# Dedicated ending for the last unit of a two-slot raw-Bass retention pipeline, with the last full iteration reordered on the compute engines

A Trainium2 kernel in raw Bass, reviewed for correctness before it was run.

## The reference

~~~python
import numpy as np
import jax
import jax.numpy as jnp
def _softmax(x, axis=-1):
    return jax.nn.softmax(x, axis=axis)
def _gelu(x):
    return jax.nn.gelu(x, approximate=True)
def _silu(x):
    return jax.nn.silu(x)
def _sigmoid(x):
    return jax.nn.sigmoid(x)
def _layernorm(x, axis=-1, eps=1e-05):
    m = jnp.mean(x, axis=axis, keepdims=True)
    v = jnp.var(x, axis=axis, keepdims=True)
    return (x - m) / jnp.sqrt(v + eps)
def _scatter_add(tgt, idx, src, axis=0):
    return tgt.at[idx].add(src)
def _segment_sum(src, seg, n):
    return jax.ops.segment_sum(src, seg, n)
kernel_name = 'mk_prb_d1_jaxref_r8_a51bbe'
def setup_inputs(seed: int=0):
    np.random.seed(seed)
    _w = jnp.asarray
    def _L0_attn_setup():
        import jax, jax.numpy as jnp
        import numpy as np
        L, H, D_MODEL, FFN = (2, 8, 128, 512)
        HD = D_MODEL // H
        SCALE_BASE = 64
        EPS = 1e-05
        def _layernorm(x, w, b):
            mu = x.mean(-1, keepdims=True)
            var = ((x - mu) ** 2).mean(-1, keepdims=True)
            return (x - mu) * jax.lax.rsqrt(var + EPS) * w + b
        def _groupnorm(y, w, b):
            B, S, _ = y.shape
            yg = y.reshape(B, S, H, HD)
            mu = yg.mean(-1, keepdims=True)
            var = ((yg - mu) ** 2).mean(-1, keepdims=True)
            yn = ((yg - mu) * jax.lax.rsqrt(var + EPS)).reshape(B, S, H * HD)
            return yn * w + b
        def _xpos_tables(S):
            scale_vec = (np.arange(0, HD, 2) + 0.4 * HD) / (1.4 * HD)
            power = (np.arange(S, dtype=np.float64) / SCALE_BASE)[:, None]
            scale = scale_vec[None, :] ** power
            half = HD // 2
            inv_freq = 1.0 / 10000.0 ** (np.arange(half, dtype=np.float64) / half)
            ang = np.arange(S, dtype=np.float64)[:, None] * inv_freq[None, :]
            sin, cos = (np.sin(ang), np.cos(ang))
            dup = lambda m: jnp.asarray(np.repeat(m, 2, axis=-1).astype(np.float32))
            return (dup(sin * scale), dup(cos * scale), dup(sin / scale), dup(cos / scale))
        def _rotate_every_two(x):
            x1, x2 = (x[..., ::2], x[..., 1::2])
            return jnp.stack((-x2, x1), axis=-1).reshape(x.shape)
        def _decay_mask(S):
            gammas = 1.0 - np.exp(np.linspace(np.log(1.0 / 32), np.log(1.0 / 64), H))
            n = np.arange(S)[:, None]
            m = np.arange(S)[None, :]
            diff = (n - m).astype(np.float64)
            D = np.where(n >= m, gammas[:, None, None] ** diff[None], 0.0)
            return jnp.asarray(D.astype(np.float32))
        key = jax.random.key(seed)
        ks = jax.random.split(key, 8)
        B, S = (2, 256)
        rn = lambda k, shape, s: jax.random.normal(k, shape, dtype=jnp.float32) * s
        return {'X': rn(ks[0], (B, S, D_MODEL), 1.0), 'ln1_w': jnp.ones((L, D_MODEL), jnp.float32), 'ln1_b': jnp.zeros((L, D_MODEL), jnp.float32), 'ln2_w': jnp.ones((L, D_MODEL), jnp.float32), 'ln2_b': jnp.zeros((L, D_MODEL), jnp.float32), 'WQ': rn(ks[1], (L, H, D_MODEL, HD), 1.0 / D_MODEL), 'WK': rn(ks[2], (L, H, D_MODEL, HD), 1.0 / D_MODEL), 'WV': rn(ks[3], (L, H, D_MODEL, HD), 1.0 / D_MODEL), 'gn_w': jnp.ones((L, D_MODEL), jnp.float32), 'gn_b': jnp.zeros((L, D_MODEL), jnp.float32), 'WG': rn(ks[4], (L, D_MODEL, D_MODEL), 1.0 / D_MODEL), 'WO': rn(ks[5], (L, D_MODEL, D_MODEL), 1.0 / D_MODEL), 'ffn_w1': rn(ks[6], (L, D_MODEL, FFN), 1.0 / np.sqrt(D_MODEL)), 'ffn_b1': jnp.zeros((L, FFN), jnp.float32), 'ffn_w2': rn(ks[7], (L, FFN, D_MODEL), 1.0 / np.sqrt(FFN)), 'ffn_b2': jnp.zeros((L, D_MODEL), jnp.float32)}
    _L0_attn_in = _L0_attn_setup()
    def _L0_ffn_setup():
        import jax, jax.numpy as jnp
        import numpy as np
        DIM = 128
        HIDDEN = 384
        SCALE = 1.0 / 127.0
        def _dequant(w_int, dtype):
            return w_int.astype(dtype) * jnp.asarray(SCALE, dtype)
        key = jax.random.key(seed)
        k_x, k_g, k_u, k_d = jax.random.split(key, 4)
        x = jax.random.normal(k_x, (4, 256, DIM), dtype=jnp.float32)
        w_gate = jax.random.randint(k_g, (HIDDEN, DIM), -127, 128, dtype=jnp.int32)
        w_up = jax.random.randint(k_u, (HIDDEN, DIM), -127, 128, dtype=jnp.int32)
        w_down = jax.random.randint(k_d, (DIM, HIDDEN), -127, 128, dtype=jnp.int32)
        return {'x': x, 'w_gate': w_gate, 'w_up': w_up, 'w_down': w_down}
    _L0_ffn_in = _L0_ffn_setup()
    _d = {'L0_attn_X': _L0_attn_in['X'], 'L0_attn_ln1_w': _L0_attn_in['ln1_w'], 'L0_attn_ln1_b': _L0_attn_in['ln1_b'], 'L0_attn_ln2_w': _L0_attn_in['ln2_w'], 'L0_attn_ln2_b': _L0_attn_in['ln2_b'], 'L0_attn_WQ': _L0_attn_in['WQ'], 'L0_attn_WK': _L0_attn_in['WK'], 'L0_attn_WV': _L0_attn_in['WV'], 'L0_attn_gn_w': _L0_attn_in['gn_w'], 'L0_attn_gn_b': _L0_attn_in['gn_b'], 'L0_attn_WG': _L0_attn_in['WG'], 'L0_attn_WO': _L0_attn_in['WO'], 'L0_attn_ffn_w1': _L0_attn_in['ffn_w1'], 'L0_attn_ffn_b1': _L0_attn_in['ffn_b1'], 'L0_attn_ffn_w2': _L0_attn_in['ffn_w2'], 'L0_attn_ffn_b2': _L0_attn_in['ffn_b2'], 'L0_ffn_w_gate': _L0_ffn_in['w_gate'], 'L0_ffn_w_up': _L0_ffn_in['w_up'], 'L0_ffn_w_down': _L0_ffn_in['w_down']}
    _x0 = _d['L0_attn_X']
    _d['L0_attn_X'] = jax.random.normal(jax.random.fold_in(jax.random.key(seed), 1), (8, 256, 128), dtype=_x0.dtype)
    del _x0
    return _d
def reference(L0_attn_X, L0_attn_ln1_w, L0_attn_ln1_b, L0_attn_ln2_w, L0_attn_ln2_b, L0_attn_WQ, L0_attn_WK, L0_attn_WV, L0_attn_gn_w, L0_attn_gn_b, L0_attn_WG, L0_attn_WO, L0_attn_ffn_w1, L0_attn_ffn_b1, L0_attn_ffn_w2, L0_attn_ffn_b2, L0_ffn_w_gate, L0_ffn_w_up, L0_ffn_w_down):
    def _L0_attn_ref(X, ln1_w, ln1_b, ln2_w, ln2_b, WQ, WK, WV, gn_w, gn_b, WG, WO, ffn_w1, ffn_b1, ffn_w2, ffn_b2):
        import jax, jax.numpy as jnp
        import numpy as np
        L, H, D_MODEL, FFN = (2, 8, 128, 512)
        HD = D_MODEL // H
        SCALE_BASE = 64
        EPS = 1e-05
        def _layernorm(x, w, b):
            mu = x.mean(-1, keepdims=True)
            var = ((x - mu) ** 2).mean(-1, keepdims=True)
            return (x - mu) * jax.lax.rsqrt(var + EPS) * w + b
        def _groupnorm(y, w, b):
            B, S, _ = y.shape
            yg = y.reshape(B, S, H, HD)
            mu = yg.mean(-1, keepdims=True)
            var = ((yg - mu) ** 2).mean(-1, keepdims=True)
            yn = ((yg - mu) * jax.lax.rsqrt(var + EPS)).reshape(B, S, H * HD)
            return yn * w + b
        def _xpos_tables(S):
            scale_vec = (np.arange(0, HD, 2) + 0.4 * HD) / (1.4 * HD)
            power = (np.arange(S, dtype=np.float64) / SCALE_BASE)[:, None]
            scale = scale_vec[None, :] ** power
            half = HD // 2
            inv_freq = 1.0 / 10000.0 ** (np.arange(half, dtype=np.float64) / half)
            ang = np.arange(S, dtype=np.float64)[:, None] * inv_freq[None, :]
            sin, cos = (np.sin(ang), np.cos(ang))
            dup = lambda m: jnp.asarray(np.repeat(m, 2, axis=-1).astype(np.float32))
            return (dup(sin * scale), dup(cos * scale), dup(sin / scale), dup(cos / scale))
        def _rotate_every_two(x):
            x1, x2 = (x[..., ::2], x[..., 1::2])
            return jnp.stack((-x2, x1), axis=-1).reshape(x.shape)
        def _decay_mask(S):
            gammas = 1.0 - np.exp(np.linspace(np.log(1.0 / 32), np.log(1.0 / 64), H))
            n = np.arange(S)[:, None]
            m = np.arange(S)[None, :]
            diff = (n - m).astype(np.float64)
            D = np.where(n >= m, gammas[:, None, None] ** diff[None], 0.0)
            return jnp.asarray(D.astype(np.float32))
        B, S, _ = X.shape
        sinq, cosq, sink, cosk = _xpos_tables(S)
        Dm = _decay_mask(S)
        for i in range(L):
            Xn = _layernorm(X, ln1_w[i], ln1_b[i])
            Q = jnp.einsum('bsd,hdk->bhsk', Xn, WQ[i])
            K = jnp.einsum('bsd,hdk->bhsk', Xn, WK[i])
            V = jnp.einsum('bsd,hdk->bhsk', Xn, WV[i])
            Q = Q * cosq + _rotate_every_two(Q) * sinq
            K = K * cosk + _rotate_every_two(K) * sink
            scores = jnp.einsum('bhsk,bhtk->bhst', Q, K) * Dm[None]
            Yh = jnp.einsum('bhst,bhtk->bhsk', scores, V)
            Y = Yh.transpose(0, 2, 1, 3).reshape(B, S, H * HD)
            Y = _groupnorm(Y, gn_w[i], gn_b[i])
            G = jax.nn.silu(Xn @ WG[i])
            Y = G * Y @ WO[i] + X
            Yn = _layernorm(Y, ln2_w[i], ln2_b[i])
            X = jax.nn.silu(Yn @ ffn_w1[i] + ffn_b1[i]) @ ffn_w2[i] + ffn_b2[i] + Y
        return X
    def _L0_ffn_ref(x, w_gate, w_up, w_down):
        import jax, jax.numpy as jnp
        import numpy as np
        DIM = 128
        HIDDEN = 384
        SCALE = 1.0 / 127.0
        def _dequant(w_int, dtype):
            return w_int.astype(dtype) * jnp.asarray(SCALE, dtype)
        wg = _dequant(w_gate, x.dtype)
        wu = _dequant(w_up, x.dtype)
        wd = _dequant(w_down, x.dtype)
        gate = jnp.einsum('bsd,hd->bsh', x, wg)
        up = jnp.einsum('bsd,hd->bsh', x, wu)
        h = jax.nn.silu(gate) * up
        return jnp.einsum('bsh,dh->bsd', h, wd)
    x = L0_attn_X
    xn = _layernorm(x, axis=-1)
    x = x + _L0_attn_ref(xn, L0_attn_ln1_w, L0_attn_ln1_b, L0_attn_ln2_w, L0_attn_ln2_b, L0_attn_WQ, L0_attn_WK, L0_attn_WV, L0_attn_gn_w, L0_attn_gn_b, L0_attn_WG, L0_attn_WO, L0_attn_ffn_w1, L0_attn_ffn_b1, L0_attn_ffn_w2, L0_attn_ffn_b2) + _L0_ffn_ref(xn, L0_ffn_w_gate, L0_ffn_w_up, L0_ffn_w_down)
    return x
_drawn_inputs = setup_inputs
def setup_inputs(seed=0):
    import zlib
    import numpy as np
    out = dict(_drawn_inputs(seed))
    spreads = {'L0_attn_ln1_w': (1.0, 0.6),
     'L0_attn_ln1_b': (0.0, 0.8),
     'L0_attn_ln2_w': (1.0, 0.6),
     'L0_attn_ln2_b': (0.0, 0.8),
     'L0_attn_gn_w': (1.0, 0.6),
     'L0_attn_gn_b': (0.0, 0.8),
     'L0_attn_ffn_b1': (0.0, 2.0),
     'L0_attn_ffn_b2': (0.0, 2.0)}
    factors = {'L0_attn_WQ': 8.0,
     'L0_attn_WK': 8.0,
     'L0_attn_WV': 8.0,
     'L0_attn_WG': 8.0,
     'L0_attn_WO': 8.0,
     'L0_attn_ffn_w1': 8.0,
     'L0_attn_ffn_w2': 8.0}
    for name, (base, spread) in spreads.items():
        noise = np.random.default_rng([zlib.crc32(name.encode()), seed]).standard_normal(out[name].shape)
        drawn = base * np.exp(spread * noise) if base else spread * noise
        out[name] = jnp.asarray(drawn.astype(out[name].dtype))
    for name, factor in factors.items():
        out[name] = (out[name] * factor).astype(out[name].dtype)
    return out
~~~

## The kernel before

This version passed the check below.

Parts that the change does not touch are left out, as marked.

~~~python
from contextlib import ExitStack
import numpy as np
import concourse.bass as bass
from concourse import mybir
F32 = mybir.dt.float32
I32 = mybir.dt.int32
ALU = mybir.AluOpType
ACT = mybir.ActivationFunctionType
AX_X = mybir.AxisListType.X
P = 128
B, S, D = 8, 256, 128
L, H = 2, 8
HD = D // H
FFN = 512
HID = 384
T = S // P
G = 4
NF = FFN // P
NS = HID // P
EPS = 1e-5
QSCALE = float(np.float32(1.0 / 127.0))
SLOTS = 2
N = B * L // SLOTS
LOOP_START, LOOP_END = 2, N - 2
LN1W, LN1B, LN2W, LN2B, GNB, B1 = 0, L, 2 * L, 3 * L, 4 * L, 5 * L
NVEC = 5 * L + L * NF
def constants():
# ... lines 28 to 32 left out
    sign = np.tile([-1.0, 1.0], half)
# ... lines 34 to 50 left out
IDENT, CAUSAL, SAMEHEAD, HEADMEAN, EVENODD = 0, P, 2 * P, 3 * P, 3 * P + H
NMASK = 3 * P + H + 2
def retention_kernel(nc, x, ln1_w, ln1_b, ln2_w, ln2_b, WQ, WK, WV, gn_w, gn_b, WG, WO,
# ... lines 54 to 56 left out
    with ctx:
        def sb(name, shape, dt=F32):
            return ctx.enter_context(nc.sbuf_tensor(name, shape, dt))
        def sem(name):
            return ctx.enter_context(nc.semaphore(name))
# ... lines 62 to 119 left out
        SC = ctx.enter_context(nc.psum_tensor("SC", [P, G, 512], F32))
        A = [ctx.enter_context(nc.psum_tensor(f"A{p}", [P, 512], F32)) for p in range(SLOTS)]
        F = [ctx.enter_context(nc.psum_tensor(f"F{k}", [P, 512], F32)) for k in range(2)]
# ... lines 123 to 140 left out
        scores_copied, scores_pool = sem2("scores_copied"), sem2("scores_pool")
        yb_ready, y_turned, y2T_ready, ffn2_done, layer_ready = (
            sem2(n) for n in ("yb_ready", "y_turned", "y2T_ready", "ffn2_done", "layer_ready"))
        ffn1_done = [[sem(f"ffn1_done{p}_{k}") for k in range(2)] for p in range(SLOTS)]
        h_ready = [[sem(f"h_ready{p}_{k}") for k in range(2)] for p in range(SLOTS)]
        xn_kept, s_turned, snT_ready, down_done, side_ready, ybx_ready, stored = (
            sem(n) for n in ("xn_kept", "s_turned", "snT_ready", "down_done", "side_ready", "ybx_ready", "stored"))
# ... lines 148 to 150 left out
        def on(n):
            return not isinstance(n, int) or 0 <= n < N
        def unit(p, n):
            if isinstance(n, int) and n == 0:
# ... lines 155 to 158 left out
        def in_layer(p, n, layer):
            return on(n) and unit(p, n)[0] == layer
        def wait(eng, s, value):
            if isinstance(value, int):
                if value > 0:
                    eng.wait_ge(s, value)
            else:
                eng.wait_ge(s, value)
        def passed(eng, s, n):
            wait(eng, s, n + 1)
        def bank_free(eng, *users):
            for s, n in users:
                if on(n):
                    passed(eng, s, n)
                    return
        def fresh(i):
            return isinstance(i, int) and i in (1, N - 1)
        def last_front(i):
            return isinstance(i, int) and i == N - 1
        def side_of(i):
            return unit(0, i)[1] if in_layer(0, i, 0) else -1
        def output_taken(p, n):
            if not on(n):
                return None, -1
            s, j = unit(p, n)
            return layer_ready[s], j
        def run(eng, iteration):
            for i in range(LOOP_START):
                iteration(i)
            with eng.Fori(LOOP_START, LOOP_END) as i:
                iteration(i)
            for i in range(LOOP_END, N + 1):
                iteration(i)
        col = lambda k: vcol[:, k:k + 1]
        ident = msk[:, IDENT:IDENT + P]
        vp_flat = [v[:, :, :, :, :].rearrange("p t g a k -> p t g (a k)") for v in vpad]
        def v_heads(p, t):
            v = vpad[p][:, t, :, :, :]
            return v[:, :, 0::3, :]
        SIDE_BANK = [1, 0, 0]
        FFN_BANK = [1, 0]
        MASK_ORDER = [(2, 3, 0), (0, 1, 2)]
        MASK_LAST = [1, 3]
        def tiles_of(buf, j):
            return buf[:, bass.ds(j * T, T), :]
        def tile_of(buf, j):
            return lambda t: buf[:, bass.ds(j * T + t, 1), :].rearrange("p a d -> p (a d)")
        block = ctx.enter_context(nc.Block())
        @block.sync
        def _(sp):
            x_v = x.rearrange("b (t p) d -> p (b t) d", p=P)
            sp.dma_start(xall[:, 0:T, :], x_v[:, 0:T, :]).then_inc(ld_x0, 16)
            sp.dma_start(msk[:, :], masks).then_inc(ld_msk, 16)
            for v, row in ((ln1_w, LN1W), (ln1_b, LN1B), (ln2_w, LN2W)):
                sp.dma_start(vrow[row:row + L, :], v).then_inc(ld_vec, 16)
            sp.dma_start(vrow[B1:B1 + L * NF, :], ffn_b1.rearrange("l (n p) -> (l n) p", p=P)).then_inc(ld_vec, 16)
            sp.dma_start(qint[2][:, :, :], w_down.rearrange("p (n q) -> p n q", n=NS)).then_inc(ld_qdown, 16)
            sp.dma_start(rot[:, :, :, :], rotation.rearrange("p (c t n) -> p c t n", c=2, t=T)).then_inc(ld_rot, 16)
            for s in range(L):
                sp.dma_start(gw[s][:, :], gn_w[s:s + 1, :].partition_broadcast(T * H)).then_inc(ld_gw[s], 16)
            for k, W in enumerate((WQ, WK, WV)):
                sp.dma_start(wqkv[1][:, k, :, :], W[1].rearrange("h d k -> d h k")).then_inc(ld_qkv[1], 16)
            o_v = out.rearrange("b (t p) d -> p (b t) d", p=P)
            def iteration(i):
                for p in range(SLOTS):
                    if not in_layer(p, i - 1, L - 1):
                        continue
                    j = unit(p, i - 1)[1]
                    passed(sp, layer_ready[L - 1], j)
                    sp.dma_start(o_v[:, bass.ds(j * T, T), :], tiles_of(xall, j)).then_inc(stored, 16)
            run(sp, iteration)
            sp.wait_ge(stored, 16 * B)
        @block.scalar
        def _(act):
            for k, W in enumerate((WQ, WK, WV)):
                act.dma_start(wqkv[0][:, k, :, :], W[0].rearrange("h d k -> d h k")).then_inc(ld_qkv[0], 16)
            for v, row in ((ln2_b, LN2B), (gn_b, GNB)):
                act.dma_start(vrow[row:row + L, :], v).then_inc(ld_vec, 16)
            act.dma_start(wg[0][:, :], WG[0]).then_inc(ld_wg[0], 16)
            act.dma_start(xall[:, T:, :], x.rearrange("b (t p) d -> p (b t) d", p=P)[:, T:, :]).then_inc(ld_x, 16)
            def x_affine(p, n):
                s, _ = unit(p, n)
                passed(act, x_turned[p], n)
                wait(act, g_done[p], n)
                nc.scalar.activation(xT[p][:, :], F[0][:, 0:S], ACT.Identity, bias=col(LN1B + s),
                                     scale=col(LN1W + s)).then_inc(xT_ready[p], 1)
            def keep_xn(j):
                passed(act, ln_done[0], j)
                nc.scalar.activation(tiles_of(lin[0], j), xn[:, :, :], ACT.Copy).then_inc(xn_kept, 1)
# ... lines 248 to 258 left out
            def qk_evacuate(p, n):
# ... lines 260 to 265 left out
                k.then_inc(qkT_ready[p], 1)
            def scores_copy(p, n):
                passed(act, scores_done[p], n)
                wait(act, scores_pool[p], n)
                nc.scalar.activation(scraw[p][:, :, :], SC[:, MASK_LAST[p], :].rearrange("p (a n) -> p a n", n=P),
                                     ACT.Copy).then_inc(scores_copied[p], 1)
            def y_evacuate(p, n):
                passed(act, y_done[p], n)
                wait(act, ys_ready[p], n)
                nc.scalar.activation(yT[p][:, :], A[p][:, 0:S], ACT.Copy).then_inc(yT_ready[p], 1)
                wait(act, gvar_done[p], n)
                nc.scalar.activation(ysq[p][:, :], A[p][:, 0:S], ACT.Square).then_inc(ysq_ready[p], 1)
            def y_affine(p, n):
                s, _ = unit(p, n)
                passed(act, y_turned[p], n)
                wait(act, ffn1_done[p][1], n)
                nc.scalar.activation(y2T[p][:, :], F[1][:, 0:S], ACT.Identity, bias=col(LN2B + s),
                                     scale=col(LN2W + s)).then_inc(y2T_ready[p], 1)
            def ffn_silu(p, k, n):
                s, _ = unit(p, n)
                wait(act, ffn2_done[p], n)
                passed(act, ffn1_done[p][k], n)
                for r in range(2):
                    f = 2 * k + r
                    h = nc.scalar.activation(hT[p][:, f, :], F[FFN_BANK[k]][:, r * S:(r + 1) * S], ACT.Silu,
                                             bias=col(B1 + s * NF + f))
                h.then_inc(h_ready[p][k], 1)
            def side_input(j):
                passed(act, s_turned, j)
# ... lines 295 to 300 left out
            def iteration(i):
# ... lines 302 to 309 left out
                if first:
                    side_silu(0, j)
                if on(j) and not first:
                    keep_xn(j)
                if on(j):
                    side_silu(1, j)
                if on(i - 1):
                    y_evacuate(1, i - 1)
                if on(j) and not first:
                    side_silu(2, j)
                if on(i - 1):
                    y_affine(0, i - 1)
                if on(i):
                    values(0, i)
                    qk_evacuate(0, i)
                if on(i - 1):
                    ffn_silu(0, 0, i - 1)
                    ffn_silu(0, 1, i - 1)
                if on(i):
                    if fresh(i):
                        scores_copy(0, i)
                        x_affine(1, i)
                    else:
                        x_affine(1, i)
                        if first:
                            side_silu(2, j)
                        scores_copy(0, i)
                    gate(1, i)
                    y_evacuate(0, i)
                if on(i - 1) and not last_front(i):
                    y_affine(1, i - 1)
                if first:
                    keep_xn(1)
                    side_input(1)
                    side_silu(0, 1)
                    side_silu(1, 1)
                if on(i):
                    values(1, i)
                    qk_evacuate(1, i)
                if last_front(i):
                    y_affine(1, i - 1)
                if on(i - 1):
                    ffn_silu(1, 0, i - 1)
                    ffn_silu(1, 1, i - 1)
                if first:
                    side_silu(2, 1)
                if on(i + 1):
                    x_affine(0, i + 1)
                if on(side_of(i + 1)):
                    side_input(side_of(i + 1))
                if on(i):
                    scores_copy(1, i)
            act.wait_ge(half_ready, 1)
            nc.scalar.activation(act_warm[:, :], half[:, 0:1], ACT.Silu)
            act.wait_ge(vec_ready, 1)
            act.wait_ge(pad_ready, 1)
            x_affine(0, 0)
            side_input(0)
            run(act, iteration)
        @block.gpsimd
        def _(pool):
            nc.gpsimd.memset(half[:, :], -0.5)
            nc.gpsimd.memset(eps[:, :], EPS).then_inc(half_ready, 1)
            for p in range(SLOTS):
                last = nc.gpsimd.memset(vpad[p][:, :, :, :, :], 0.0)
            last.then_inc(pad_ready, 1)
            for k, W in enumerate((w_gate, w_up)):
                pool.dma_start(qint[k][:, :, :], W.rearrange("(n p) d -> p n d", p=P)).then_inc(ld_q, 16)
            pool.wait_ge(half_ready, 1)
            def ln_root(k, j):
                passed(pool, ln_mv[k], j)
                nc.gpsimd.tensor_tensor(ve[k][:, :], mv[k][:, :, 1], eps[:, :], ALU.add).then_inc(ln_eps[k], 1)
                passed(pool, ln_eps[k], j)
                wait(pool, ln_done[k], j)
                nc.gpsimd.tensor_tensor(rs[k][:, :], ve[k][:, :], half[:, 0:T], ALU.pow).then_inc(ln_rstd[k], 1)
            def rotate_sum(p, n):
                passed(pool, rot_parts[p], n)
                wait(pool, state_done[p], n)
                nc.gpsimd.tensor_tensor(qk[p][:, :, :], rcos[p][:, :, :], rsin[p][:, :, :], ALU.add).then_inc(qk_ready[p], 1)
            def group_root(p, n):
                passed(pool, gvar_ready[p], n)
                wait(pool, grstd_turned[p], n)
                nc.gpsimd.tensor_tensor(grs[p][:, :], gve[p][:, :], half[:, :], ALU.pow).then_inc(grstd_ready[p], 1)
            def residual_plus_bias(p, n):
                s, j = unit(p, n)
                passed(pool, yres_ready[p], n)
                nc.gpsimd.tensor_tensor(yb[p][:, :, :], yres[p][:, :, :],
                                        b2[s][:, :].unsqueeze(1).broadcast_to([P, T, D]), ALU.add).then_inc(yb_ready[p], 1)
                if s == L - 1:
                    passed(pool, yb_ready[p], n)
                    passed(pool, side_ready, j)
                    nc.gpsimd.tensor_tensor(ybx[:, :, :], yb[p][:, :, :], tiles_of(xall, j),
                                            ALU.add).then_inc(ybx_ready, 1)
            def later_loads():
                for s in range(L):
                    pool.dma_start(w1[s][:, :], ffn_w1[s]).then_inc(ld_w1[s], 16)
                    pool.dma_start(w2[s][:, :, :], ffn_w2[s].rearrange("(n p) d -> p n d", p=P)).then_inc(ld_w2[s], 16)
                    pool.dma_start(b2[s][:, :], ffn_b2[s:s + 1, :].partition_broadcast(P)).then_inc(ld_b2[s], 16)
                pool.dma_start(wg[1][:, :], WG[1]).then_inc(ld_wg[1], 16)
                pool.dma_start(wo[1][:, :], WO[1]).then_inc(ld_wo[1], 16)
            def mask_last(p, n):
                passed(pool, scores_copied[p], n)
                wait(pool, y_done[p], n)
                nc.gpsimd.tensor_tensor(sc[p][:, MASK_LAST[p], :, :], scraw[p][:, :, :],
                                        msk[:, CAUSAL:CAUSAL + P].unsqueeze(1).broadcast_to([P, 2 * T, P]),
                                        ALU.mult).then_inc(scores_pool[p], 1)
            def iteration(i):
                first = isinstance(i, int) and i == 0
                if first:
                    ln_root(0, 1)
                if on(i):
                    rotate_sum(0, i)
                if in_layer(1, i, 1) and not fresh(i):
                    ln_root(2, i)
                if first:
                    ln_root(2, 0)
                    later_loads()
                if on(i - 1):
                    group_root(1, i - 1)
                if not first and on(side_of(i + 1)):
                    ln_root(0, side_of(i + 1))
                if isinstance(i, int) and i == 1:
                    for s in range(L):
                        pool.wait_ge(ld_b2[s], 16)
                if on(i - 1):
                    residual_plus_bias(0, i - 1)
                if in_layer(1, i, 1) and fresh(i):
                    ln_root(2, i)
                if on(i):
                    mask_last(0, i)
                if on(i - 1):
                    ln_root(4, i - 1)
                if on(i):
                    rotate_sum(1, i)
                    group_root(0, i)
                if first:
                    ln_root(0, 2)
                if on(i + 1):
                    ln_root(1, i + 1)
                if on(i - 1):
                    residual_plus_bias(1, i - 1)
                if on(i):
                    mask_last(1, i)
                    ln_root(3, i)
            ln_root(0, 0)
            ln_root(1, 0)
            pool.dma_start(wo[0][:, :], WO[0]).then_inc(ld_wo[0], 16)
            pool.dma_start(spr[:, :, :], spread.rearrange("p (t d) -> p t d", t=T)).then_inc(ld_spr, 16)
            run(pool, iteration)
        @block.vector
        def _(dve):
            def ln_statistics(k, src, n):
                wait(dve, ln_eps[k], n)
                if not isinstance(n, int):
                    passed(dve, ld_x, n)
                for t in range(T):
                    b = nc.vector.bn_stats(st[k][:, t, :], src(t))
                b.then_inc(ln_stats[k], 1)
                if not isinstance(n, int):
                    dve.wait_ge(ld_x, 16)
                passed(dve, ln_stats[k], n)
                for t in range(T):
                    b = nc.vector.bn_aggr(mv[k][:, t, :], st[k][:, t, :])
                b.then_inc(ln_mv[k], 1)
            def ln_normalise(k, dst, src, j):
                passed(dve, ln_rstd[k], j)
                for t in range(T):
# ... lines 477 to 479 left out
            def tile(buf):
                return lambda t: buf[:, t, :]
            def input_stats(j):
                if isinstance(j, int) and j == 1:
                    dve.wait_ge(ld_x, 16)
                ln_statistics(0, tile_of(xall, j), j)
            def input_norm(j):
                if not (isinstance(j, int) and j == 0):
                    passed(dve, s_turned, j - 1)
                    passed(dve, xn_kept, j - 1)
# ... lines 490 to 517 left out
            def mask_scores(p, k, n):
# ... lines 519 to 522 left out
                nc.vector.tensor_tensor(sc[p][:, g, :, :], SC[:, g, :].rearrange("p (a n) -> p a n", n=P),
                                        msk[:, CAUSAL:CAUSAL + P].unsqueeze(1).broadcast_to([P, 2 * T, P]),
                                        ALU.mult).then_inc(masked[p][k], 1)
            def group_variance(p, n):
                passed(dve, gvar_done[p], n)
                wait(dve, grstd_ready[p], n)
                nc.vector.tensor_scalar(gve[p][:, :], A[p][:, 0:T * H], EPS, None, ALU.add).then_inc(gvar_ready[p], 1)
            def group_rstd(p, n):
                passed(dve, grstd_turned[p], n)
                wait(dve, grstd_spread[p], n)
                nc.vector.tensor_copy(grT[p][:, :], A[p][0:T * H, 0:P]).then_inc(grstdT_ready[p], 1)
            def gate_y(p, n):
                s, _ = unit(p, n)
                passed(dve, grstd_spread[p], n)
# ... lines 537 to 541 left out
                nc.vector.scalar_tensor_tensor(out=zT[p][:, :], in0=ys[p][:, :], scalar=col(GNB + s), in1=gT[p][:, :],
                                               op0=ALU.add, op1=ALU.mult).then_inc(z_ready[p], 1)
            def add_residual(p, n):
                s, j = unit(p, n)
                passed(dve, o_done[p], n)
# ... lines 547 to 549 left out
                nc.vector.tensor_tensor(yres[p][:, :, :], A[p][:, 0:S].rearrange("p (t d) -> p t d", t=T),
                                        tiles_of(lin[s], j), ALU.add).then_inc(yres_ready[p], 1)
            def ln2_stats(p, n):
                passed(dve, yres_ready[p], n)
                ln_statistics(3 + p, tile(yres[p]), n)
            def ln2_norm(p, n):
                wait(dve, y_turned[p], n)
                ln_normalise(3 + p, nrm2[p], tile(yres[p]), n)
            def layer_out(p, n):
                s, j = unit(p, n)
                passed(dve, ffn2_done[p], n)
# ... lines 561 to 601 left out
            def iteration(i):
# ... lines 603 to 637 left out
                if on(i - 1):
                    if not fresh(i):
                        gate_y(1, i - 1)
                    layer_out(0, i - 1)
                if in_layer(1, i, 1) and fresh(i):
                    ln1_stats(1, i)
                    gate_y(1, i - 1)
                    ln1_norm(1, i)
                if on(i):
                    mask_scores(0, 0, i)
                    mask_scores(0, 1, i)
                if on(i - 1):
                    add_residual(1, i - 1)
                if on(i):
                    mask_scores(0, 2, i)
                if on(i - 1):
                    ln2_stats(1, i - 1)
                if on(i):
                    rotate_cos(1, i)
                    rotate_sin(1, i)
                if on(i - 1):
                    ln2_norm(1, i - 1)
                if on(i):
                    group_variance(0, i)
                if on(j):
                    side_out(j)
                if first:
                    centre_values(1)
                    spread_weights(1)
                    side_product(0, 1)
                    side_product(1, 1)
                    input_stats(2)
                    side_product(2, 1)
                    input_norm(2)
                if on(i + 1):
                    ln1_stats(0, i + 1)
                if on(i):
                    mask_state(1, i)
                    group_rstd(0, i)
                if on(i + 1):
                    ln1_norm(0, i + 1)
                if on(i - 1) and not last_front(i):
                    layer_out(1, i - 1)
                if on(i):
                    gate_y(0, i)
                if first:
                    side_out(1)
                if on(i):
                    mask_scores(1, 0, i)
                    mask_scores(1, 1, i)
                    if not last_front(i):
                        add_residual(0, i)
                    mask_scores(1, 2, i)
                if last_front(i):
                    layer_out(1, i - 1)
                    add_residual(0, i)
                if on(i):
                    ln2_stats(0, i)
            dve.wait_ge(ld_x0, 16)
            input_stats(0)
            input_norm(0)
            ln1_stats(0, 0)
            ln1_norm(0, 0)
            centre_values(0)
            dve.wait_ge(vec_turned, 1)
            nc.vector.tensor_copy(vcol[:, :], A[0][:, 0:NVEC]).then_inc(vec_ready, 1)
            side_weights()
            input_stats(1)
            side_weights_out()
            dve.wait_ge(ld_rot, 16)
            run(dve, iteration)
        @block.tensor
        def _(pe):
            mm = nc.tensor.matmul
            def x_turn(p, n):
                passed(pe, ln_done[1 + p], n)
                for t in range(T):
                    m = nc.tensor.transpose(F[0][:, t * P:(t + 1) * P], nrm[p][:, t, :], ident)
                m.then_inc(x_turned[p], 1)
            def project(p, n):
                s, _ = unit(p, n)
                passed(pe, xT_ready[p], n)
                for t in range(T):
                    bank_free(pe, (masked[1 - p][t], n if p else n - 1))
                    m = mm(SC[:, 2 * p + t, 0:3 * D], xT[p][:, t * P:(t + 1) * P],
                           wqkv[s][:, :, :, :].rearrange("p c h k -> p (c h k)"), start=True, stop=True)
                m.then_inc(qkv_done[p], 1)
                bank_free(pe, (yres_ready[p], n - 1))
                mm(A[p][:, 0:S], wg[s][:, :], xT[p][:, :], start=True, stop=True).then_inc(g_done[p], 1)
            def qk_turn(p, n):
# ... lines 728 to 733 left out
                m.then_inc(qk_turned[p], 1)
            def state(p, n):
                passed(pe, qkT_ready[p], n)
                passed(pe, v_ready[p], n)
                mm(A[p][:, 0:D], qk[p][:, 0, D:2 * D], v_heads(p, 0), start=True, stop=True).then_inc(state_done[p], 1)
            def scores(p, r, t, n):
                if (r, t) == (0, 0):
                    passed(pe, qkT_ready[p], n)
# ... lines 742 to 746 left out
                if (r, t) == (1, T - 1):
                    m.then_inc(scores_done[p], 1)
            def attend(p, n):
                for k in range(G - 1):
                    passed(pe, masked[p][k], n)
# ... lines 752 to 759 left out
                mm(A[p][:, P:2 * P], stm[p][:, :], qT[p][:, P:2 * P], start=False, stop=True,
                   skip_group_check=True).then_inc(y_done[p], 1)
            def variance(p, n):
                passed(pe, ysq_ready[p], n)
                for t in range(T):
                    m = mm(A[p][:, t * H:(t + 1) * H], ysq[p][:, t * P:(t + 1) * P], msk[:, HEADMEAN:HEADMEAN + H],
                           start=True, stop=True)
                m.then_inc(gvar_done[p], 1)
            def rstd_turn(p, n):
                passed(pe, grstd_ready[p], n)
                nc.tensor.transpose(A[p][0:T * H, 0:P], grs[p][:, :], ident).then_inc(grstd_turned[p], 1)
            def rstd_spread(p, n):
                s, _ = unit(p, n)
                passed(pe, grstdT_ready[p], n)
                for t in range(T):
                    m = mm(A[p][:, t * P:(t + 1) * P], gspread[s][:, t, :], grT[p][:, :], start=True, stop=True)
                m.then_inc(grstd_spread[p], 1)
            def project_out(p, n):
                s, _ = unit(p, n)
                passed(pe, z_ready[p], n)
                for t in range(T):
                    m = mm(A[p][:, t * P:(t + 1) * P], zT[p][:, t * P:(t + 1) * P], wo[s][:, :], start=True, stop=True)
                m.then_inc(o_done[p], 1)
            def y_turn(p, n):
                passed(pe, ln_done[3 + p], n)
                for t in range(T):
                    m = nc.tensor.transpose(F[1][:, t * P:(t + 1) * P], nrm2[p][:, t, :], ident)
                m.then_inc(y_turned[p], 1)
            def ffn_in(p, k, n):
                s, _ = unit(p, n)
                for r in range(2):
# ... lines 791 to 793 left out
                m.then_inc(ffn1_done[p][k], 1)
            def ffn_out(p, t, k, n):
                s, _ = unit(p, n)
                passed(pe, h_ready[p][k], n)
# ... lines 798 to 827 left out
            def iteration(i):
# ... lines 829 to 835 left out
                    pe.wait_ge(gspread_ready[1], 1)
                if on(i - 1):
                    project_out(0, i - 1)
                if on(j) and not first:
                    side_in(0, j)
                if on(i):
                    project(0, i)
                if first:
                    pe.wait_ge(sw_ready, 1)
                    side_in(0, j)
                if on(j):
                    side_in(1, j)
                if on(i - 1):
                    attend(1, i - 1)
                if on(j) and not first:
                    bank_free(pe, (sh_ready[1], j))
                    side_in(2, j)
                if on(i - 1):
                    if not on(i):
                        variance(1, i - 1)
                    bank_free(pe, (sh_ready[0], j), output_taken(1, i - 2))
                    y_turn(0, i - 1)
                if on(i):
                    qk_turn(0, i)
                if on(i - 1):
                    if on(i):
                        variance(1, i - 1)
                    passed(pe, y2T_ready[0], i - 1)
                    ffn_in(0, 0, i - 1)
                    bank_free(pe, (sh_ready[2], j), (xT_ready[0], i), (h_ready[1][1], i - 2))
                    ffn_in(0, 1, i - 1)
                if on(i):
                    bank_free(pe, (masked[1][2], i - 1))
                    bank_free(pe, (scores_copied[1], i - 1))
                    scores(0, 0, 0, i)
                    state(0, i)
                if on(i - 1):
                    ffn_out(0, 0, 0, i - 1)
                    ffn_out(0, 0, 1, i - 1)
                    rstd_turn(1, i - 1)
                    if fresh(i):
                        ffn_out(0, 1, 0, i - 1)
                        ffn_out(0, 1, 1, i - 1)
                if on(i):
                    scores(0, 0, 1, i)
                if on(i - 1):
                    rstd_spread(1, i - 1)
                    if not fresh(i):
                        ffn_out(0, 1, 0, i - 1)
                if on(i) and not fresh(i):
                    bank_free(pe, (h_ready[0][1], i - 1), (sh_ready[1], j))
                    x_turn(1, i)
                if on(i):
                    scores(0, 1, 0, i)
                if first:
                    bank_free(pe, (xT_ready[1], i))
                    side_in(2, j)
                if on(i - 1) and not fresh(i):
                    ffn_out(0, 1, 1, i - 1)
                if on(i):
                    scores(0, 1, 1, i)
                if on(i) and fresh(i):
                    bank_free(pe, (h_ready[0][1], i - 1))
                    x_turn(1, i)
                if on(i - 1):
                    project_out(1, i - 1)
                if on(j):
                    bank_free(pe, (xT_ready[1], i))
                    side_down(0, j)
                if first:
# ... lines 906 to 910 left out
                if on(i):
                    project(1, i)
                    attend(0, i)
                if last_front(i):
                    qk_turn(1, i)
                if on(j):
                    side_down(1, j)
                if on(i - 1):
                    bank_free(pe, output_taken(0, i - 1))
                    y_turn(1, i - 1)
                if first:
                    side_turn(1)
                if on(i):
                    variance(0, i)
                if first:
                    side_in(0, 1)
                    bank_free(pe, (side_ready, j))
                    side_in(1, 1)
                if on(i) and not last_front(i):
                    qk_turn(1, i)
                if on(i - 1):
                    passed(pe, y2T_ready[1], i - 1)
                    ffn_in(1, 0, i - 1)
                if first:
                    bank_free(pe, (sh_ready[1], 1))
                    side_in(2, 1)
                if on(i - 1):
                    bank_free(pe, (side_ready, j), (h_ready[0][1], i - 1))
                    ffn_in(1, 1, i - 1)
                if on(i):
                    bank_free(pe, (masked[0][2], i))
                    bank_free(pe, (scores_copied[0], i))
                    scores(1, 0, 0, i)
                    state(1, i)
                if last_front(i):
                    scores(1, 0, 1, i)
                    rstd_turn(0, i)
                    scores(1, 1, 0, i)
                    scores(1, 1, 1, i)
                    rstd_spread(0, i)
                if on(i - 1):
                    ffn_out(1, 0, 0, i - 1)
                    ffn_out(1, 0, 1, i - 1)
                if on(i) and not last_front(i):
                    rstd_turn(0, i)
                    scores(1, 0, 1, i)
                    rstd_spread(0, i)
                if on(i - 1):
                    ffn_out(1, 1, 0, i - 1)
                    ffn_out(1, 1, 1, i - 1)
                if on(i) and not last_front(i):
                    scores(1, 1, 0, i)
                if first:
                    for t in range(T):
                        side_down(t, 1)
                if on(i + 1):
                    bank_free(pe, (h_ready[1][1], i - 1), (side_ready, 1))
                    x_turn(0, i + 1)
                if on(side_of(i + 1)):
                    bank_free(pe, output_taken(1, i - 1), (sh_ready[0], 1))
                    side_turn(side_of(i + 1))
                if on(i) and not last_front(i):
                    scores(1, 1, 1, i)
            pe.wait_ge(ld_msk, 16)
            pe.wait_ge(ld_vec, 16 * 6)
            nc.tensor.transpose(A[0][:, 0:NVEC], vrow[:, :], msk[0:NVEC, IDENT:IDENT + NVEC]).then_inc(vec_turned, 1)
            pe.wait_ge(vec_ready, 1)
            x_turn(0, 0)
            side_turn(0)
            side_weights()
            pe.wait_ge(ld_wg[0], 16)
            pe.wait_ge(wv_ready[0], 1)
            run(pe, iteration)
_INS = ["L0_attn_X", "L0_attn_ln1_w", "L0_attn_ln1_b", "L0_attn_ln2_w", "L0_attn_ln2_b", "L0_attn_WQ", "L0_attn_WK",
        "L0_attn_WV", "L0_attn_gn_w", "L0_attn_gn_b", "L0_attn_WG", "L0_attn_WO", "L0_attn_ffn_w1", "L0_attn_ffn_b1",
        "L0_attn_ffn_w2", "L0_attn_ffn_b2", "L0_ffn_w_gate", "L0_ffn_w_up", "L0_ffn_w_down"]
def kernel(**inputs):
    import concourse.bacc as bacc
    from concourse.bass_utils import run_bass_kernel_spmd
    nc = bacc.Bacc("TRN2", target_bir_lowering=False, num_devices=1)
    arrays, args = {}, []
    given = [(name, np.ascontiguousarray(inputs[name])) for name in _INS] + list(constants().items())
    for name, a in given:
        arrays[f"in_{name}"] = a
        args.append(nc.dram_tensor(f"in_{name}", a.shape, mybir.dt.from_np(a.dtype), kind="ExternalInput").ap())
    out = nc.dram_tensor("out", (B, S, D), F32, kind="ExternalOutput").ap()
    retention_kernel(nc, *args, out)
    r = run_bass_kernel_spmd(nc, [arrays], core_ids=[0])
    return r.results[0]["out"]
~~~

## The change

The eight-step pipeline used to finish with an extra generic iteration `N`, in which only the back halves of both slots remained. The change gives each compute engine its own `ending()` with a hand-chosen order for those back halves, so that the two slots overlap better once there is no front work left. It also reorders iteration `N - 1`. Slot 1's scores, their copy and masks and `attend(1, i)` move earlier, and `gate_y(0, i)` moves behind the masks, so slot 1 reaches its group norm sooner.

~~~diff
--- before.py
+++ after.py
@@ -181,15 +181,16 @@
             if not on(n):
                 return None, -1
             s, j = unit(p, n)
             return layer_ready[s], j
-        def run(eng, iteration):
+        def run(eng, iteration, ending):
             for i in range(LOOP_START):
                 iteration(i)
             with eng.Fori(LOOP_START, LOOP_END) as i:
                 iteration(i)
-            for i in range(LOOP_END, N + 1):
+            for i in range(LOOP_END, N):
                 iteration(i)
+            ending()
         col = lambda k: vcol[:, k:k + 1]
         ident = msk[:, IDENT:IDENT + P]
         vp_flat = [v[:, :, :, :, :].rearrange("p t g a k -> p t g (a k)") for v in vpad]
         def v_heads(p, t):
@@ -225,9 +226,9 @@
                         continue
                     j = unit(p, i - 1)[1]
                     passed(sp, layer_ready[L - 1], j)
                     sp.dma_start(o_v[:, bass.ds(j * T, T), :], tiles_of(xall, j)).then_inc(stored, 16)
-            run(sp, iteration)
+            run(sp, iteration, lambda: iteration(N))
             sp.wait_ge(stored, 16 * B)
         @block.scalar
         def _(act):
             for k, W in enumerate((WQ, WK, WV)):
@@ -347,8 +348,9 @@
                     values(1, i)
                     qk_evacuate(1, i)
                 if last_front(i):
                     y_affine(1, i - 1)
+                    scores_copy(1, i)
                 if on(i - 1):
                     ffn_silu(1, 0, i - 1)
                     ffn_silu(1, 1, i - 1)
                 if first:
@@ -356,17 +358,23 @@
                 if on(i + 1):
                     x_affine(0, i + 1)
                 if on(side_of(i + 1)):
                     side_input(side_of(i + 1))
-                if on(i):
+                if on(i) and not last_front(i):
                     scores_copy(1, i)
+            def ending():
+                y_evacuate(1, N - 1)
+                for p in range(SLOTS):
+                    y_affine(p, N - 1)
+                    for k in range(2):
+                        ffn_silu(p, k, N - 1)
             act.wait_ge(half_ready, 1)
             nc.scalar.activation(act_warm[:, :], half[:, 0:1], ACT.Silu)
             act.wait_ge(vec_ready, 1)
             act.wait_ge(pad_ready, 1)
             x_affine(0, 0)
             side_input(0)
-            run(act, iteration)
+            run(act, iteration, ending)
         @block.gpsimd
         def _(pool):
             nc.gpsimd.memset(half[:, :], -0.5)
             nc.gpsimd.memset(eps[:, :], EPS).then_inc(half_ready, 1)
@@ -449,14 +457,21 @@
                 if on(i - 1):
                     residual_plus_bias(1, i - 1)
                 if on(i):
                     mask_last(1, i)
-                    ln_root(3, i)
+                    if not last_front(i):
+                        ln_root(3, i)
+            def ending():
+                group_root(1, N - 1)
+                ln_root(3, N - 1)
+                residual_plus_bias(0, N - 1)
+                ln_root(4, N - 1)
+                residual_plus_bias(1, N - 1)
             ln_root(0, 0)
             ln_root(1, 0)
             pool.dma_start(wo[0][:, :], WO[0]).then_inc(ld_wo[0], 16)
             pool.dma_start(spr[:, :, :], spread.rearrange("p (t d) -> p t d", t=T)).then_inc(ld_spr, 16)
-            run(pool, iteration)
+            run(pool, iteration, ending)
         @block.vector
         def _(dve):
             def ln_statistics(k, src, n):
                 wait(dve, ln_eps[k], n)
@@ -677,9 +692,9 @@
                 if on(i + 1):
                     ln1_norm(0, i + 1)
                 if on(i - 1) and not last_front(i):
                     layer_out(1, i - 1)
-                if on(i):
+                if on(i) and not last_front(i):
                     gate_y(0, i)
                 if first:
                     side_out(1)
                 if on(i):
@@ -688,12 +703,23 @@
                     if not last_front(i):
                         add_residual(0, i)
                     mask_scores(1, 2, i)
                 if last_front(i):
+                    gate_y(0, i)
                     layer_out(1, i - 1)
                     add_residual(0, i)
                 if on(i):
                     ln2_stats(0, i)
+            def ending():
+                group_variance(1, N - 1)
+                ln2_norm(0, N - 1)
+                group_rstd(1, N - 1)
+                gate_y(1, N - 1)
+                add_residual(1, N - 1)
+                ln2_stats(1, N - 1)
+                layer_out(0, N - 1)
+                ln2_norm(1, N - 1)
+                layer_out(1, N - 1)
             dve.wait_ge(ld_x0, 16)
             input_stats(0)
             input_norm(0)
             ln1_stats(0, 0)
@@ -704,9 +730,9 @@
             side_weights()
             input_stats(1)
             side_weights_out()
             dve.wait_ge(ld_rot, 16)
-            run(dve, iteration)
+            run(dve, iteration, ending)
         @block.tensor
         def _(pe):
             mm = nc.tensor.matmul
             def x_turn(p, n):
@@ -850,17 +876,14 @@
                 if on(j) and not first:
                     bank_free(pe, (sh_ready[1], j))
                     side_in(2, j)
                 if on(i - 1):
-                    if not on(i):
-                        variance(1, i - 1)
                     bank_free(pe, (sh_ready[0], j), output_taken(1, i - 2))
                     y_turn(0, i - 1)
                 if on(i):
                     qk_turn(0, i)
                 if on(i - 1):
-                    if on(i):
-                        variance(1, i - 1)
+                    variance(1, i - 1)
                     passed(pe, y2T_ready[0], i - 1)
                     ffn_in(0, 0, i - 1)
                     bank_free(pe, (sh_ready[2], j), (xT_ready[0], i), (h_ready[1][1], i - 2))
                     ffn_in(0, 1, i - 1)
@@ -927,8 +950,17 @@
                     bank_free(pe, (side_ready, j))
                     side_in(1, 1)
                 if on(i) and not last_front(i):
                     qk_turn(1, i)
+                if last_front(i):
+                    bank_free(pe, (masked[0][2], i))
+                    bank_free(pe, (scores_copied[0], i))
+                    scores(1, 0, 0, i)
+                    state(1, i)
+                    scores(1, 0, 1, i)
+                    scores(1, 1, 0, i)
+                    scores(1, 1, 1, i)
+                    rstd_turn(0, i)
                 if on(i - 1):
                     passed(pe, y2T_ready[1], i - 1)
                     ffn_in(1, 0, i - 1)
                 if first:
@@ -936,22 +968,20 @@
                     side_in(2, 1)
                 if on(i - 1):
                     bank_free(pe, (side_ready, j), (h_ready[0][1], i - 1))
                     ffn_in(1, 1, i - 1)
-                if on(i):
+                if on(i) and not last_front(i):
                     bank_free(pe, (masked[0][2], i))
                     bank_free(pe, (scores_copied[0], i))
                     scores(1, 0, 0, i)
                     state(1, i)
                 if last_front(i):
-                    scores(1, 0, 1, i)
-                    rstd_turn(0, i)
-                    scores(1, 1, 0, i)
-                    scores(1, 1, 1, i)
                     rstd_spread(0, i)
                 if on(i - 1):
                     ffn_out(1, 0, 0, i - 1)
                     ffn_out(1, 0, 1, i - 1)
+                if last_front(i):
+                    attend(1, i)
                 if on(i) and not last_front(i):
                     rstd_turn(0, i)
                     scores(1, 0, 1, i)
                     rstd_spread(0, i)
@@ -970,8 +1000,28 @@
                     bank_free(pe, output_taken(1, i - 1), (sh_ready[0], 1))
                     side_turn(side_of(i + 1))
                 if on(i) and not last_front(i):
                     scores(1, 1, 1, i)
+            def ending():
+                n = N - 1
+                variance(1, n)
+                project_out(0, n)
+                rstd_turn(1, n)
+                rstd_spread(1, n)
+                bank_free(pe, output_taken(1, n - 1))
+                y_turn(0, n)
+                project_out(1, n)
+                for p in range(SLOTS):
+                    if p == 1:
+                        bank_free(pe, output_taken(0, n))
+                        y_turn(1, n)
+                    passed(pe, y2T_ready[p], n)
+                    ffn_in(p, 0, n)
+                    bank_free(pe, (h_ready[1 - p][1], n - 1 + p))
+                    ffn_in(p, 1, n)
+                    for t in range(T):
+                        for k in range(2):
+                            ffn_out(p, t, k, n)
             pe.wait_ge(ld_msk, 16)
             pe.wait_ge(ld_vec, 16 * 6)
             nc.tensor.transpose(A[0][:, 0:NVEC], vrow[:, :], msk[0:NVEC, IDENT:IDENT + NVEC]).then_inc(vec_turned, 1)
             pe.wait_ge(vec_ready, 1)
@@ -979,9 +1029,9 @@
             side_turn(0)
             side_weights()
             pe.wait_ge(ld_wg[0], 16)
             pe.wait_ge(wv_ready[0], 1)
-            run(pe, iteration)
+            run(pe, iteration, ending)
 _INS = ["L0_attn_X", "L0_attn_ln1_w", "L0_attn_ln1_b", "L0_attn_ln2_w", "L0_attn_ln2_b", "L0_attn_WQ", "L0_attn_WK",
         "L0_attn_WV", "L0_attn_gn_w", "L0_attn_gn_b", "L0_attn_WG", "L0_attn_WO", "L0_attn_ffn_w1", "L0_attn_ffn_b1",
         "L0_attn_ffn_w2", "L0_attn_ffn_b2", "L0_ffn_w_gate", "L0_ffn_w_up", "L0_ffn_w_down"]
 def kernel(**inputs):
~~~

## The check

The check is the build for the chip, then a run in the instruction-level simulator with its race detector on. The run must end, and the outputs must be finite and agree with the reference within bounds. The ways it can end:

A. it passes
B. a data race: two accesses to the same memory (SBUF, PSUM or DRAM) that nothing orders, a PSUM bank conflict among them
C. a semaphore race: a wait that different increments can meet, or an increment or clear that is not ordered with a wait and can change what the wait sees
D. deadlock or hang: instructions wait on each other for ever, whether the build finds the cycle, the simulator stops, or the run times out
E. NaN or inf turns up in an output or on the way
F. wrong values: finite, but they differ from the reference by more than the check allows
G. a read of memory that was never written or still holds another tile's data, or an access out of bounds
H. the build refuses the kernel: no space, an operand or instruction that the hardware rules do not allow, or a check of the builder such as low-precision accumulation
I. the chip stops the program with an error

## The review, before the run

`N` is 8, so iterations 0 to 7 run and `ending()` handles n = 7. The visible uses imply that slot 0 holds batch 6 and slot 1 batch 7 at n = 7, both in layer 1. It is the only step with both slots in the last layer.

**Least trusted: `ybx`.** One buffer and one semaphore `ybx_ready` serve both slots. The Pool engine writes it in `residual_plus_bias` whenever `s == L - 1`. `layer_out` on the Vector engine is its only plausible reader; that body is partly omitted.

The writer waits only on `yres_ready[p]`, `yb_ready[p]` and `side_ready`. None of these says the previous contents were read. Reuse is protected indirectly: the previous `layer_out` must precede, in Vector program order, the `add_residual` whose `yres_ready` releases the next write.

- Steady state: only slot 1 uses `ybx`. `layer_out(1, i - 1)` runs in iteration i, before `add_residual(1, i)` in iteration i + 1. Safe.
- Iteration 7: `layer_out(1, i - 1)` still precedes `add_residual(0, i)`, so the write for (0, 7) is safe.
- Old iteration 8: `layer_out(0, i - 1)` came before `add_residual(1, i - 1)`, so the write for (1, 7) was safe.
- New `ending()`: `gate_y(1)`, `add_residual(1)`, `ln2_stats(1)`, `layer_out(0)`, `ln2_norm(1)`, `layer_out(1)`. The read for (0, 7) now follows both events that can release the next write.

On Pool, the ending runs `residual_plus_bias(0, N - 1)`, `ln_root(4, N - 1)`, `residual_plus_bias(1, N - 1)`. The `ln_root` waits for `ln_mv[4]` ≥ 8, set by `ln2_stats(1)`, and for `ln_done[4]` ≥ 7, from n = 6. The second residual waits for `yres_ready[1]` ≥ 8, then its own `yb_ready[1]`, then `side_ready` ≥ 8. None descends from `layer_out(0, 7)`.

Meanwhile `layer_out(0, 7)` waits for `ffn2_done[0]` ≥ 8, behind slot 0's remaining feed-forward matmuls and four Silu activations. Pool needs only a small root and two 256-element adds. Its overwrite of `ybx` is unordered with the Vector read and may land first, giving batch 6 batch 7's residual. A wait for `ybx_ready` ≥ 7 cannot help, since the eighth increment also satisfies it.

**Deadlock.** In iteration 7, PE issues all slot-1 scores, `rstd_turn(0)`, `ffn_in(1, 0)`, `ffn_in(1, 1)`, `rstd_spread(0)`, two `ffn_out` calls, then `attend(1)`.
- Vector's `group_rstd(0)` precedes the slot-1 masks, and `gate_y(0)` follows them, so no cycle forms.
- Scalar's `scores_copy(1, 7)` precedes `ffn_silu(1, 0, 6)`, matching PE.
- `add_residual(0, 7)` needs `project_out(0)` after `variance(1)`, which needs only Scalar's squares.
- Pool's `group_root(1)` before `ln_root(3)` matches `group_variance(1)` before `ln2_norm(0)`.

**PSUM.**
- F[1]: `y_turn(0, 7)` waits for `output_taken(1, 6)`, `layer_ready[1]` ≥ 6. `y_turn(1, 7)` waits for `output_taken(0, 7)`, ≥ 7. Both are right.
- F[0]: `ffn_in(0, 1, 7)` waits for `h_ready[1][1]` ≥ 7 and `ffn_in(1, 1, 7)` for `h_ready[0][1]` ≥ 8. Safe.
- SC: the moved slot-1 scores retain waits on `masked[0][2]` and `scores_copied[0]`. No later projection reuses the banks.
- A[0] and A[1]: every later write follows its reader's semaphore (`ysq_ready`, `grstd_ready`, `grstdT_ready`, `z_ready`).
- `attend(1, 7)` sits between the two `ffn_out` column groups but uses another bank, so F[1]'s accumulation is untouched.

**Counts.** Each visible operation at n = 7 occurs exactly once. `scores_copy(1)` and `gate_y(0)` moved under complementary guards, `ln_root(3)` moved to `ending()`, and `attend(1)` moved out of iteration `N`, which PE no longer runs. Sync still runs `iteration(N)`, storing batches 6 and 7 for `16 * B` in all.

**Shapes, dtypes, numerics.** No operand changes.

The remaining doubt is whether the run reports the unordered pair itself or only the wrong batch 6.

A 4%, B 86%, C 1%, D 2%, E 0%, F 6%, G 0%, H 1%, I 0%.

Forecast: B.

## The result

The version failed with a data race.

~~~text
RaceCondition: Single-core race (core 0)
READ(ybx) without proper synchronization with prior op WRITE(ybx) which is Pool instruction #173, but this READ is only synchronized with Pool instructions through #169.
Prior Instruction I-805 :  PL TensorTensor wait:S[side_ready]>=8 out=[dt.float32@ybx_set:[[256, 128], [1, 256]]] in=[dt.float32@yb1_set:[[256, 128], [1, 256]], dt.float32@xall_set+1792:[[2048, 128], [1, 256]]] op=AluOpType.add  update:S[ybx_ready]++1
Current Instruction I-1551 : DVE TensorTensor wait:S[ybx_ready]>=7 out=[dt.float32@xall_set+1536:[[2048, 128], [1, 256]]] in=[dt.float32@F1_set:[[512, 128], [1, 256]], dt.float32@ybx_set:[[256, 128], [1, 256]]] op=AluOpType.add  update:S[layer_ready1]++1
~~~

## The repair

A later version passed the same check. Against the failing version:

~~~diff
--- before.py
+++ after.py
@@ -459,18 +459,19 @@
                 if on(i):
                     mask_last(1, i)
                     if not last_front(i):
                         ln_root(3, i)
             def ending():
                 group_root(1, N - 1)
                 ln_root(3, N - 1)
                 residual_plus_bias(0, N - 1)
                 ln_root(4, N - 1)
+                passed(pool, layer_ready[L - 1], unit(0, N - 1)[1])
                 residual_plus_bias(1, N - 1)
             ln_root(0, 0)
             ln_root(1, 0)
             pool.dma_start(wo[0][:, :], WO[0]).then_inc(ld_wo[0], 16)
             pool.dma_start(spr[:, :, :], spread.rearrange("p (t d) -> p t d", t=T)).then_inc(ld_spr, 16)
             run(pool, iteration, ending)
         @block.vector
         def _(dve):
             def ln_statistics(k, src, n):
~~~

## Why

`ybx` is a single buffer with a single semaphore, `ybx_ready`, and both slots use it when `s == L - 1`. The Pool engine fills it in `residual_plus_bias`. The message shows its reader: a Vector add of F1 and `ybx` into `xall`, which increments `layer_ready1`.

The offsets identify the two parties. A tile is 128 columns and a batch has `T` = 2 tiles. The read's output at `xall_set+1536` is tile 12, hence batch 6: `layer_out(0, N - 1)`. The write's input at `xall_set+1792` is tile 14, hence batch 7: `residual_plus_bias(1, N - 1)`. The waits agree: `ybx_ready` >= 7 for batch 6 and `side_ready` >= 8 for batch 7.

The Pool numbers agree too. Suppose #169 is the `ybx` add for batch 6, which brings `ybx_ready` to 7. Then `ln_root(4, N - 1)` contributes #170 and #171, the second slot's `yb` add is #172, and its `ybx` add is #173. The read's wait therefore covers Pool through #169, and #173 stands outside every order the read has.

The Pool writer waits for `yres_ready[p]`, its own `yb_ready[p]` and `side_ready`. None of these says that the earlier content was consumed. Until this change, Vector program order closed the gap. The old last iteration ran `layer_out(0, i - 1)` before `add_residual(1, i - 1)`. `add_residual` increments `yres_ready[1]`, so the Pool engine could not start the second slot's residual until Vector had passed the first slot's read.

The new Vector `ending()` runs `add_residual(1, N - 1)`, `ln2_stats(1, N - 1)` and only then `layer_out(0, N - 1)`. The last Vector events on which the second Pool write depends (`yres_ready[1]`, and `ln_mv[4]` through `ln_root(4, N - 1)`) now come before the read. The read also waits for slot 0's feed-forward result. The report lists the write as the prior operation, which suggests that the overwrite came first in the simulated run.

Earlier steps are not exposed. In the steady state only slot 1 is in the last layer, and `layer_out(1, i - 1)` precedes that slot's next `add_residual`. At iteration N - 1, `layer_out(1, i - 1)` still precedes `add_residual(0, i)`.

The repair is one line: `passed(pool, layer_ready[L - 1], unit(0, N - 1)[1])`. With batch 6 it waits for `layer_ready[1]` >= 7. The increment sits on the instruction that reads `ybx`. The last-layer outputs run in batch order on one engine, so the seventh increment is that read; the eighth comes later, from `layer_out(1, N - 1)`. The next `ybx` write is now ordered after the read, which cures the reuse itself rather than hiding it from the checker.

The wait forms no cycle. `layer_out(0, N - 1)` needs nothing that Pool issues after the wait, and `ln_root(4, N - 1)`, which `ln2_norm(1, N - 1)` needs, stands before it. The repaired version passed, and the other reordering on the compute engines stands unchanged.

The new wait also holds back the `yb[1]` add, which does not touch `ybx`. A wait placed just before the `ybx` add, a second `ybx` buffer, or `layer_out(0, N - 1)` moved back before `add_residual(1, N - 1)` would also remove the conflict (not run).

The evidence does not show the numerical damage in batch 6, since the run stopped at the race. The omitted lines of `layer_out` are known only through the message.

## On a chip

It could do harm on a chip: the Trainium skill's page "Trainium Architecture — The Big Picture" says that engines run in parallel and that unsynchronised access to the same memory is a real hazard. Batch 6 could be written with all or part of batch 7's residual and no error. Whether chip timing would bring the overwrite ahead of the read is not run.

## The review in hindsight

The review named the fault and chose the right letter. The deciding step was to ask what says the old `ybx` content was read. It found no direct wait, only "Vector program order", and then compared that order step by step: "The read for (0, 7) now follows both events that can release the next write."

It also checked the Pool waits one by one (`ln_mv[4]`, `yres_ready[1]`, `yb_ready[1]`, `side_ready` ≥ 8) and found that none descends from `layer_out(0, 7)`. The tool message shows exactly this pair, with `side_ready` >= 8 on the write and `ybx_ready` >= 7 on the read.

It inferred the reader from partly omitted code and said so; the message confirms it. The remaining doubt, whether the run would report the pair or only wrong values for batch 6, was settled by the race report.

## What to carry to other kernels

When instructions are reordered on one engine, list each single-copy buffer and ask which wait tells its next writer that the last reader is done. If the answer is "the reader stands before some other instruction whose semaphore the writer waits on", that order is a hidden contract, and moving either instruction can break it. A ready semaphore from writer to reader protects only the first direction; reuse needs an order from reader back to writer, such as a wait on the increment that the reading instruction itself makes. Give special care to prologue and ending trips in which two slots share a buffer that only one uses in the steady state.
